# A change to a kernel

A Trainium2 kernel in raw Bass for eight cores. Each change is traced through the code before it is run; then its result is given, and at the end why.

## The inputs

From the reference program:

~~~python
kernel_name = 'mk_prb_d1_jaxref_1024_2764e6'
~~~

The reference program's inputs, by name, type and shape, before any split over the cores:

~~~text
L0_attn_x: float32 [8, 4096, 1024]
L0_attn_W_in: float32 [4192, 1024]
L0_attn_W_dt: float32 [2048, 64]
L0_attn_b_dt: float32 [2048]
L0_attn_A_log: float32 [2048, 16]
L0_attn_D: float32 [2048]
L0_attn_conv_w: float32 [2048, 1, 4]
L0_attn_conv_b: float32 [2048]
L0_attn_W_out: float32 [1024, 2048]
L0_attn_ln_g: float32 [1024]
L0_attn_ln_b: float32 [1024]
L0_ffn_CB: float32 [1024, 1024]
L0_ffn_SCB: float32 [1024]
L0_ffn_bias: float32 [1024]
~~~

## The kernel

This version passes the check below. Parts that the changes do not touch are left out, as marked.

~~~python
import math
import numpy as np
from contextlib import ExitStack
import concourse.bass as bass
import concourse.mybir as mybir
from concourse.bass_utils import run_bass_kernel_spmd
F32 = mybir.dt.float32
F32R = mybir.dt.float32r
BF16 = mybir.dt.bfloat16
AF = mybir.ActivationFunctionType
ALU = mybir.AluOpType
L, D, DI, NS, RK = 4096, 1024, 2048, 16, 64
NJ = DI // 128
NK = D // 128
T = 1024
NW = L // T
NTB = T // 128
NSTEP = NW * NJ
NG = NSTEP * NS
NB = NG // 4
EPS = 1e-5
def build_nc():
# ... lines 23 to 28 left out
    Wx = din("Wx", [NJ, 128, NK * 128])
    Wz = din("Wz", [NJ, 128, NK * 128])
    Wpre_in = din("Wpre_in", [128, NK * 96])
    Wdt_in = din("Wdt_in", [RK, DI])
    WoU = din("WoU", [6, 128, 8 * 512])
# ... lines 34 to 39 left out
    lnrow = din("lnrow", [4, D])
    out = nc.dram_tensor("out", [L, D], F32, kind="ExternalOutput").ap()
    h_WoU = dscr("h_WoU", [6, 128, 8 * 512], BF16)
    h_xnT = dscr("h_xnT", [128, NK, L], BF16)
    h_C = dscr("h_C", [NW, NS, T], BF16)
    h_yg = dscr("h_yg", [128, NJ, L], BF16)
    stk = ExitStack()
    ent = stk.enter_context
    with stk:
        def sem(name):
            return ent(nc.semaphore(name))
        def sb(name, shape, dtype):
# ... lines 52 to 71 stand in the diff
        qO = [sem("qOa"), sem("qOb"), sem("qOc")]
        qWT = sem("qWT")
        A_neg = sb("A_neg", [128, NJ * NS], F32)
# ... lines 75 to 81 stand in the diff
        identb = sb("identb", [128, 128], BF16)
        cns = sb("cns", [128, 4], F32)
        lng = sb("lng", [128, D], F32)
        lnb = sb("lnb", [128, D], F32)
# ... lines 86 to 97 stand in the diff
        st1 = sb("st1", [128, NW * NTB, 4], F32)
        dtp = [sb("dtp_a", [RK, T], BF16), sb("dtp_b", [RK, T], BF16)]
        Cev = sb("Cev", [80, 128], BF16)
        Btn = [sb("Btn_a", [128, NTB, NS], BF16), sb("Btn_b", [128, NTB, NS], BF16)]
        BD = sb("BD", [128, NS, NTB, 128], BF16)
        xs = sb("xs", [128, T + 4], F32R)
# ... lines 104 to 120 stand in the diff
        rr = sb("rr", [128, D], F32)
        ff = sb("ff", [128, D], F32)
        st2 = sb("st2", [128, 8], F32)
        pXt = [ent(nc.psum_tensor("pX_a", [128, T], F32)), ent(nc.psum_tensor("pX_b", [128, T], F32))]
        pYt = ent(nc.psum_tensor("pY_t", [128, T], F32))
        pM = ent(nc.psum_tensor("pM_t", [128, T], F32))
        M0, M1 = pM[:, 0:512], pM[:, 512:1024]
# ... lines 128 to 133 left out
        def o_step(s):
            return s - NJ if NJ <= s < NSTEP else None
        def ln2_step(s):
            q = o_step(s - 1)
            return q // 2 if q is not None and q % 2 == 1 else None
        NOQ = (NW - 1) * NJ
# ... lines 140 to 149 stand in the diff
            else:
                eng.wait_ge(qX1[2], 16 * (i - NTB + 1))
        def T_wait(eng, i):
            if i < NTB:
                eng.wait_ge(qT[i % 2], 16 * (i // 2 + 1))
            else:
                eng.wait_ge(qT[0], 16 * (NTB // 2 + i - NTB + 1))
# ... lines 157 to 162 left out
        def x2_wait(eng, i):
            if i < NOT:
                eng.wait_ge(qX2[0], 16 * (i + 1))
            else:
                k = i - NOT
                eng.wait_ge(qX2[k % 2], 16 * ((NOT if k % 2 == 0 else 0) + k // 2 + 1))
# ... lines 169 to 177 left out
        def _(sync):
            sync.dma_start(out=identf[:], in_=ident).then_inc(qC, 16)
            sync.dma_start(out=A_neg[:], in_=A_logr).then_inc(qC, 16)
            sync.dma_start(out=convw[:], in_=convw_c).then_inc(qC, 16)
            sync.dma_start(out=convb[:], in_=convb_c).then_inc(qC, 16)
            sync.dma_start(out=bdt[:], in_=bdt_c).then_inc(qC, 16)
# ... lines 184 to 191 stand in the diff
                if i + 2 < NTB:
                    sync.dma_start(out=xin_of(i)[:], in_=x[tok(i + 2), :]).then_inc(qX1[i % 2], 16)
                T_wait(sync, i)
# ... lines 195 to 211 stand in the diff
                else:
                    sync.wait_ge(qWS, 16 * 6)
                src = h_WoU[u % 6].rearrange("p (k o) -> p k o", o=512)
                sync.dma_start(out=wo[u % 2][:], in_=src).then_inc(qWO[u % 2], 16)
            for s in range(-1, NSTEP):
# ... lines 217 to 225 stand in the diff
                    if i > NTB:
                        sync.wait_ge(pLN, i)
                        sync.wait_ge(qXS[1], 16 * (i - NTB))
# ... lines 229 to 252 stand in the diff
                q = o_step(s)
                if q is not None:
                    wo_load(3 * q + 2)
# ... lines 256 to 261 stand in the diff
            sync.wait_ge(pX, NG)
            for u in range(4):
                sync.dma_start(out=wo_tail(u), in_=h_WoU[u].rearrange("p (k o) -> p k o", o=512)).then_inc(qWT, 16)
            for k in range(NTB):
                i = NOT + k
                sync.wait_ge(vO, k + 1)
                sync.dma_start(out=out[tok(i), :], in_=out_tail[k % 2][:]).then_inc(qO[k % 2], 16)
            sync.wait_ge(qO[2], 16 * NOT)
# ... lines 270 to 272 left out
        def _(tensor):
            tensor.wait_ge(qCW, 32)
            tensor.wait_ge(vC, 1)
            def ln_small(i):
                src = xnT[:, :, tok(i)] if i < NTB else xnTt[:]
# ... lines 278 to 289 left out
            def do_X(g):
# ... lines 291 to 294 left out
                if s % NJ == 0:
                    if w == 0:
                        tensor.wait_ge(vBD, n + 1)
                    else:
                        tensor.wait_ge(gBD, (w - 1) * NS + n + 1)
                if g >= 2:
                    tensor.wait_ge(vS, g - 1)
                for tb in range(NTB):
                    ins = tensor.matmul(pXt[g % 2][:, tok(tb)], dtuT[s % 2][:, tb, :], BD[:, n, tb, :], start=True, stop=True)
                ins.then_inc(pX, 1)
            def do_y(b):
                s, q = divmod(b, 4)
# ... lines 307 to 316 stand in the diff
                        hs = slice(h * 512, (h + 1) * 512)
                        ins = tensor.matmul(pYt[:, hs], identb[:], hb[b % 2][:, k, hs], start=False, stop=(q == 3 and k == 3))
                ins.then_inc(pY, 1)
            for s in range(-1, NSTEP):
                w, j = divmod(s, NJ)
                p = s + 1
                pw, pj = divmod(p, NJ)
                q = o_step(s)
                more = p < NSTEP
# ... lines 326 to 336 stand in the diff
                                tensor.wait_ge(aOY, o_step(s - 1) + 1)
                            elif s >= 0:
# ... lines 339 to 347 stand in the diff
                        tensor.wait_ge(gK, p + 1)
                        tensor.wait_ge(aXS, p + 1)
                        for h in range(2):
                            for k in range(4):
                                ins = tensor.matmul((M0, M1)[h], kdiag[:, k, :], xs[:, h * 512 + k:h * 512 + k + 512], start=(k == 0), stop=(k == 3))
                        ins.then_inc(pCV, 1)
                    if more and n == 6:
                        tensor.wait_ge(aU, p + 1)
                        if pj == 0:
                            tensor.wait_ge(aSM, NTB * (pw + 1))
                        for h in range(2):
                            ins = tensor.matmul((M0, M1)[h], Wdt[:, tok(pj)], dtp[pw % 2][:, h * 512:(h + 1) * 512], start=True, stop=True)
# ... lines 360 to 393 stand in the diff
            tensor.wait_ge(aOY, NOQ)
            tensor.wait_ge(aOF, NOQ)
            tensor.wait_ge(vS, NG)
            for k in range(NTB):
                i = NOT + k
                po, pf = pO_tail[k % 2]
# ... lines 400 to 402 left out
                for h in range(2):
                    hs = slice(h * 512, (h + 1) * 512)
                    for jj in range(NJ):
                        ins = tensor.matmul(po[:, hs], ygt_tail[k % 2][:, jj, :], wo_tail(3 * h + jj // 8)[:, jj % 8, :], start=(jj == 0), stop=(jj == 15))
                ins.then_inc(pT, 1)
                if k >= 2:
                    tensor.wait_ge(vT2, k - 1)
                for h in range(2):
                    hs = slice(h * 512, (h + 1) * 512)
                    for kk in range(NK):
                        ins = tensor.matmul(pf[:, hs], xnT[:, kk, tok(k)], wo_tail(3 * h + 2)[:, kk, :], start=(kk == 0), stop=(kk == 7))
# ... lines 414 to 423 stand in the diff
            def rstd(dst, src, mid, eps, done, k):
                scalar.activation(out=mid, in_=src, func=AF.Ln, scale=cns[:, 0:1], bias=eps).then_inc(done, 1)
                scalar.wait_ge(done, 2 * k + 1)
                scalar.activation(out=dst, in_=mid, func=AF.Exp, scale=-0.5).then_inc(done, 1)
            def rstd1(i):
                scalar.activation(out=st[:, 4:5], in_=st[:, 3:4], func=AF.Ln, scale=cns[:, 0:1], bias=cns[:, 1:2]).then_inc(aRS, 1)
                scalar.wait_ge(aRS, 2 * i + 1)
# ... lines 431 to 433 left out
            def ln_small(i):
# ... lines 435 to 437 left out
                scalar.copy(out=dtp[wb][:, tok(i % NTB)], in_=ps[0:RK, 0:128])
                if i >= 1:
                    scalar.wait_ge(qCS, 16 * i)
                scalar.copy(out=Cev[64:80, :], in_=ps[64:80, 0:128])
                scalar.copy(out=Btn[wb][:, i % NTB, :], in_=ps[:, 128:144]).then_inc(aSM, 1)
            for i in range(NTB):
# ... lines 444 to 450 stand in the diff
                    ln_small(i - 1)
# ... lines 452 to 457 stand in the diff
                pw, pj = divmod(p, NJ)
                more = p < NSTEP
                qp = o_step(s - 1)
                t1 = ln1_step(s)
                ts = lnsmall_step(s)
                t2 = ln2_step(s)
                for n in range(NS):
# ... lines 465 to 539 stand in the diff
                scalar.wait_ge(vR, k + 1)
                stats(out_tail[k % 2][:], st2, nst).then_inc(aS2, 1)
                nst += 1
                scalar.wait_ge(vT2, k + 1)
                rstd(st2[:, 5:6], st2[:, 3:4], st2[:, 4:5], cns[:, 1:2], aR2, NOT + k)
        @block.vector
        def _(vector):
            vector.memset(cns[:, 0:1], 1.0 / D)
            vector.memset(cns[:, 1:2], EPS)
# ... lines 549 to 560 stand in the diff
            vector.tensor_scalar(out=A_neg[:], in0=A_neg[:], scalar1=-1.0, scalar2=None, op0=ALU.mult).then_inc(vC, 1)
            tiny = 0
            for i in range(NTB):
                vector.wait_ge(aST, i + 1)
                vector.tensor_scalar(out=st[:, 2:3], in0=st[:, 0:1], scalar1=-1.0 / D, scalar2=None, op0=ALU.mult).then_inc(vK, 1)
                tiny += 1
# ... lines 567 to 579 left out
            def scan(g):
                s, n = divmod(g, NS)
                w, j = divmod(s, NJ)
                b = g // 4
                vector.wait_ge(pX, g + 1)
                vector.wait_ge(aE, g + 1)
                if n % 4 == 0:
                    if b >= 2:
                        vector.wait_ge(pY, b - 1)
# ... lines 589 to 595 stand in the diff
                w, j = divmod(s, NJ)
                vector.wait_ge(vS, 4 * b + 4)
                if w + 1 < NW:
# ... lines 599 to 613 stand in the diff
                po, pf = pO_tail[k % 2]
                xr, rt = xres_tail[k % 2], out_tail[k % 2]
                if k >= 2:
                    vector.wait_ge(qO[k % 2], 16 * (k // 2))
                elif k == 0:
                    vector.wait_ge(qO[2], 16 * NOT)
# ... lines 620 to 643 left out
                vector.scalar_tensor_tensor(out=rt[:], in0=rt[:], scalar=st2[:, 5:6], in1=ff[:],
                                            op0=ALU.mult, op1=ALU.add).then_inc(vK, 1)
                small += 1
                vector.wait_ge(vK, small)
                vector.wait_ge(gXB, k + 1)
                vector.tensor_tensor(out=rt[:], in0=rt[:], in1=xr[:], op=ALU.add).then_inc(vO, 1)
        @block.gpsimd
        def _(gpsimd):
# ... lines 652 to 672 stand in the diff
                p = s + 1
# ... lines 674 to 752 stand in the diff
                    gpsimd.dma_start(out=out[tok(t2), :], in_=rr[:]).then_inc(qO[2], 16)
                if t1 is not None:
                    gpsimd.wait_ge(aRS, 2 * t1 + 2)
                    gpsimd.wait_ge(gTI, t1 - NTB + 1)
                    T_wait(gpsimd, t1 - 1)
                    gpsimd.tensor_copy(out=st1[:, t1, 1:2], in_=st[:, 2:3])
                    gpsimd.tensor_scalar(out=xn[:], in0=xin[:], scalar1=st[:, 2:3], scalar2=st1[:, t1, 0:1],
                                         op0=ALU.add, op1=ALU.mult).then_inc(gXN, 1)
                if q is not None and q % 2 == 0:
                    i = q // 2
                    if i >= 1:
                        gpsimd.wait_ge(gO, i)
                    gpsimd.dma_start(out=xres[:], in_=x[tok(i), :]).then_inc(qX2[0], 16)
                nx = ln1_step(s + 1)
                if nx is not None:
# ... lines 768 to 782 stand in the diff
                i = NOT + k
                if k >= 2:
                    gpsimd.wait_ge(pT, 2 * k - 3)
                gpsimd.dma_start(out=ygt_tail[k % 2], in_=h_yg[:, :, tok(i)]).then_inc(qYT[k % 2], 16)
                if k == 0:
                    gpsimd.wait_ge(gO, NOT)
# ... lines 789 to 809 left out
        hs = slice(h * 512, (h + 1) * 512)
# ... lines 811 to 842 left out
~~~

## The check

Each version is built for the chip and then run in the instruction-level simulator with its race detector on. The run must end, and the outputs must be finite and agree with the reference within bounds. A version can fail by a data race, a semaphore race, a deadlock, NaN or inf, wrong values, a read of memory that it has not written, or a refusal by the build. The simulator fills memory that was never written with NaN and refuses most reads of bytes that still belong to an earlier tile.

## Change 1, to the kernel above

~~~diff
--- before.py
+++ after.py
@@ -52,20 +52,19 @@
             return ent(nc.sbuf_tensor(name, shape, dtype))
         pX, pY, pXS, pCV, pDT, pLN, pZ, pOU, pT = [sem(n) for n in (
             "pX", "pY", "pXS", "pCV", "pDT", "pLN", "pZ", "pOU", "pT")]
-        aC, aE, aXS, aU, aDT, aZ, aYS, aOY, aOF, aST, aRS, aSM, aS2, aR2, aSQ, aV = [sem(n) for n in (
-            "aC", "aE", "aXS", "aU", "aDT", "aZ", "aYS", "aOY", "aOF", "aST", "aRS", "aSM", "aS2", "aR2", "aSQ", "aV")]
+        aC, aE, aXS, aU, aDT, aZ, aYS, aOY, aOF, aST, aRS, aSM, aS2, aR2, aSQ, aV, aFR = [sem(n) for n in (
+            "aC", "aE", "aXS", "aU", "aDT", "aZ", "aYS", "aOY", "aOF", "aST", "aRS", "aSM", "aS2", "aR2", "aSQ", "aV", "aFR")]
         vC, vS, vK, vH, vTI, vXN, vBD, vR, vT2, vO = [sem(n) for n in (
             "vC", "vS", "vK", "vH", "vTI", "vXN", "vBD", "vR", "vT2", "vO")]
-        gK, gHU, gDT, gDTU, gYG, gBD, gTI, gXN, gR, gT2, gO, gSEQ, gXB = [sem(n) for n in (
-            "gK", "gHU", "gDT", "gDTU", "gYG", "gBD", "gTI", "gXN", "gR", "gT2", "gO", "gSEQ", "gXB")]
-        qC, qCW, qWS, qXW, qCS, qXL = [sem(n) for n in ("qC", "qCW", "qWS", "qXW", "qCS", "qXL")]
+        gK, gHU, gDT, gDTU, gYG, gBD, gTI, gXN, gR, gT2, gO, gSEQ, gXB, gFF, gLN, gDD = [sem(n) for n in (
+            "gK", "gHU", "gDT", "gDTU", "gYG", "gBD", "gTI", "gXN", "gR", "gT2", "gO", "gSEQ", "gXB", "gFF", "gLN", "gDD")]
+        qC, qCW, qWS, qXW, qCS, qXL, qLN, qWx, qWz, qYS = [sem(n) for n in (
+            "qC", "qCW", "qWS", "qXW", "qCS", "qXL", "qLN", "qWx", "qWz", "qYS")]
         qX1 = [sem("qX1a"), sem("qX1b"), sem("qX1c")]
         qT = [sem("qTa"), sem("qTb")]
         qXS = [sem("qXSa"), sem("qXSb")]
-        qW = [sem("qWa"), sem("qWb")]
-        qCB = [sem("qCBa"), sem("qCBb")]
+        qCB = [sem("qCBa"), sem("qCBb"), sem("qCBc"), sem("qCBd")]
         qDT = [sem("qDTa"), sem("qDTb")]
-        qYS = [sem("qYSa"), sem("qYSb")]
         qWO = [sem("qWOa"), sem("qWOb")]
         qYT = [sem("qYTa"), sem("qYTb")]
         qX2 = [sem("qX2a"), sem("qX2b")]
@@ -75,7 +74,6 @@
         convw = sb("convw", [128, NJ * 4], F32)
         convb = sb("convb", [128, NJ], F32)
         bdt = sb("bdt", [128, NJ], F32)
-        bdt60 = sb("bdt60", [128, NJ], F32)
         Dcol = sb("Dcol", [128, NJ], F32)
         Dhl = sb("Dhl", [128, NJ, 2], BF16)
         identf = sb("identf", [128, 128], F32)
@@ -86,12 +84,11 @@
         scb = sb("scb", [128, D], F32)
         Wpre = sb("Wpre", [128, NK, 96], BF16)
         Wdt = sb("Wdt", [RK, DI], BF16)
-        wx = [sb("wx_a", [128, NK, 128], BF16), sb("wx_b", [128, NK, 128], BF16)]
-        wz = [sb("wz_a", [128, NK, 128], BF16), sb("wz_b", [128, NK, 128], BF16)]
+        wx = sb("wx", [128, NK, 128], BF16)
+        wz = sb("wz", [128, NK, 128], BF16)
         wo = [sb("wo_a", [128, 8, 512], BF16), sb("wo_b", [128, 8, 512], BF16)]
         xin = sb("xin", [128, D], F32)
         xn = sb("xn", [128, D], BF16)
-        junk = sb("junk", [128, D], BF16)
         xnT = sb("xnT", [128, NK, T], BF16)
         xnTt = sb("xnTt", [128, NK, 128], BF16)
         st = sb("st", [128, 8], F32)
@@ -104,17 +101,16 @@
         hist = sb("hist", [128, NJ, 4], F32R)
         kdiag = sb("kdiag", [128, 4, 128], F32R)
         ddiag = [sb("ddiag_a", [128, 2, 128], BF16), sb("ddiag_b", [128, 2, 128], BF16)]
-        ut = [sb("ut_a", [128, T], BF16), sb("ut_b", [128, T], BF16)]
+        ut = sb("ut", [128, T], BF16)
         dt = [sb("dt_a", [128, T], BF16), sb("dt_b", [128, T], BF16)]
         dtu = sb("dtu", [128, T], BF16)
         dtuT = [sb("dtuT_a", [128, NTB, 128], BF16), sb("dtuT_b", [128, NTB, 128], BF16)]
         sz = [sb("sz_a", [128, T], BF16), sb("sz_b", [128, T], BF16)]
-        dA = [sb("dA_" + c, [128, T], F32) for c in "abcd"]
+        dA = [sb("dA_" + c, [128, T], F32) for c in "abc"]
         hb = [sb("hb_a", [128, 4, T], BF16), sb("hb_b", [128, 4, T], BF16)]
         carry = sb("carry", [128, NJ * NS], BF16)
-        Cbc = [sb("Cbc_a", [128, 4, T], BF16), sb("Cbc_b", [128, 4, T], BF16)]
+        Cbc = sb("Cbc", [128, NS, T], BF16)
         ysb = sb("ysb", [128, T], F32)
-        yg = [sb("yg_a", [128, T], BF16), sb("yg_b", [128, T], BF16)]
         ygt = sb("ygt", [128, NJ, 128], BF16)
         xnt = sb("xnt", [128, NK, 128], BF16)
         xres = sb("xres", [128, D], F32)
@@ -140,10 +136,12 @@
         NOT = NOQ // 2
         def tok(i):
             return slice(i * 128, (i + 1) * 128)
+        def h_C_of(i):
+            return h_C[i // NTB][:, tok(i % NTB)]
         def xin_of(i):
             return (xin, xres)[i % 2] if i < NTB else xin
         def xn_of(i):
-            return (xn, yg[0])[i % 2] if i < NTB else xn
+            return (xn, sz[0])[i % 2] if i < NTB else xn
         def x1_wait(eng, i):
             if i < NTB:
                 eng.wait_ge(qX1[i % 2], 16 * (i // 2 + 1))
@@ -184,8 +182,6 @@
             sync.dma_start(out=Dcol[:], in_=D_c).then_inc(qC, 16)
             for i in range(2):
                 sync.dma_start(out=xin_of(i)[:], in_=x[tok(i), :]).then_inc(qX1[i % 2], 16)
-            for r, dst in enumerate((lng, lnb, scb, ff)):
-                sync.dma_start(out=dst[:], in_=lnrow[r:r + 1, :].to_broadcast([128, D])).then_inc(qC, 16)
             for i in range(NTB):
                 sync.wait_ge(vXN, i + 1)
                 sync.dma_start_transpose(out=xnT[:, :, tok(i)], in_=xn_of(i)[:]).then_inc(qT[i % 2], 16)
@@ -195,17 +191,16 @@
                 sync.dma_start(out=h_xnT[:, :, tok(i)], in_=xnT[:, :, tok(i)]).then_inc(qXS[0], 16)
                 if i >= 1:
                     sync.wait_ge(aSM, i)
-                    sync.dma_start(out=h_C[(i - 1) // NTB][:, tok((i - 1) % NTB)], in_=Cev[64:80, :]).then_inc(qCS, 16)
+                    sync.dma_start(out=h_C_of(i - 1), in_=Cev[64:80, :]).then_inc(qCS, 16)
             sync.wait_ge(aSM, NTB)
-            sync.dma_start(out=h_C[0][:, tok(NTB - 1)], in_=Cev[64:80, :]).then_inc(qCS, 16)
-            def cbc_load(b):
-                w, q = b // (4 * NJ), b % 4
-                if b % (4 * NJ) == 0:
+            sync.dma_start(out=h_C_of(NTB - 1), in_=Cev[64:80, :]).then_inc(qCS, 16)
+            def cbc_load(w, q):
+                if q == 0:
                     sync.wait_ge(qCS, 16 * NTB * (w + 1))
-                if b >= 2:
-                    sync.wait_ge(vH, b - 1)
+                if w >= 1:
+                    sync.wait_ge(vH, 4 * (NJ * w - 1) + q + 1)
                 src = h_C[w][4 * q:4 * q + 4, :].unsqueeze(0).to_broadcast([128, 4, T])
-                sync.dma_start(out=Cbc[b % 2][:], in_=src).then_inc(qCB[b % 2], 16)
+                sync.dma_start(out=Cbc[:, 4 * q:4 * q + 4, :], in_=src).then_inc(qCB[q], 16)
             def wo_load(u):
                 if u >= 2:
                     sync.wait_ge(pOU, u - 1)
@@ -217,9 +212,10 @@
                 w, j = divmod(s, NJ)
                 p = s + 1
                 if s == -1:
-                    cbc_load(0)
-                if s >= 0:
-                    cbc_load(4 * s + 1)
+                    for q in range(4):
+                        cbc_load(0, q)
+                if s >= 1 and j == 0:
+                    cbc_load(w, 3)
                 i = ln1_step(s - 1)
                 if i is not None:
                     sync.wait_ge(gXN, i - NTB + 1)
@@ -229,24 +225,17 @@
                     sync.dma_start_transpose(out=xnTt[:], in_=xn[:]).then_inc(qT[0], 16)
                     T_wait(sync, i)
                     sync.dma_start(out=h_xnT[:, :, tok(i)], in_=xnTt[:]).then_inc(qXS[1], 16)
-                if s >= 0:
-                    cbc_load(4 * s + 2)
+                if j == NJ - 1 and 0 <= s and w + 1 < NW:
+                    cbc_load(w + 1, 0)
+                    cbc_load(w + 1, 1)
+                if i is not None:
+                    sync.wait_ge(aSM, i + 1)
+                    sync.dma_start(out=h_C_of(i), in_=Cev[64:80, :]).then_inc(qCS, 16)
                 if p < NSTEP:
                     sync.wait_ge(gDTU, p + 1)
                     if p >= 2:
                         sync.wait_ge(pX, 16 * (p - 1))
                     sync.dma_start_transpose(out=dtuT[p % 2][:], in_=dtu[:]).then_inc(qDT[p % 2], 16)
-                if s >= 0:
-                    cbc_load(4 * s + 3)
-                if i is not None:
-                    sync.wait_ge(aSM, i + 1)
-                    sync.dma_start(out=h_C[i // NTB][:, tok(i % NTB)], in_=Cev[64:80, :]).then_inc(qCS, 16)
-                if j == NJ - 2 and 0 <= s and w + 1 < NW:
-                    sync.wait_ge(pZ, p + 1)
-                    sync.wait_ge(qXS[1], 16 * NTB * (w + 1))
-                    sync.dma_start(out=xnT[:], in_=h_xnT[:, :, (w + 1) * T:(w + 2) * T]).then_inc(qXW, 16)
-                if 0 <= s and 4 * s + 4 < NB:
-                    cbc_load(4 * s + 4)
                 if s == NJ - 1:
                     wo_load(0)
                     wo_load(1)
@@ -256,6 +245,12 @@
                     if q + 1 < NOQ:
                         wo_load(3 * q + 3)
                         wo_load(3 * q + 4)
+                if j == NJ - 1 and 0 <= s and w + 1 < NW:
+                    cbc_load(w + 1, 2)
+                if j == NJ - 2 and 0 <= s and w + 1 < NW:
+                    sync.wait_ge(pZ, p + 1)
+                    sync.wait_ge(qXS[1], 16 * NTB * (w + 1))
+                    sync.dma_start(out=xnT[:], in_=h_xnT[:, :, (w + 1) * T:(w + 2) * T]).then_inc(qXW, 16)
             for u in (4, 5):
                 sync.wait_ge(pOU, 3 * NOQ)
                 sync.dma_start(out=wo_tail(u), in_=h_WoU[u].rearrange("p (k o) -> p k o", o=512)).then_inc(qWT, 16)
@@ -307,10 +302,11 @@
                 if q == 0:
                     if s >= 1:
                         tensor.wait_ge(aYS, s)
+                    tensor.wait_ge(gDD, s + 1)
                     for h in range(2):
                         hs = slice(h * 512, (h + 1) * 512)
                         for r in range(2):
-                            tensor.matmul(pYt[:, hs], ddiag[s % 2][:, r, :], ut[s % 2][:, hs], start=(r == 0), stop=False)
+                            tensor.matmul(pYt[:, hs], ddiag[s % 2][:, r, :], ut[:, hs], start=(r == 0), stop=False)
                 tensor.wait_ge(vH, b + 1)
                 for k in range(4):
                     for h in range(2):
@@ -326,11 +322,9 @@
                 for n in range(NS):
                     if 0 <= 16 * s + n + 1 < NG:
                         do_X(16 * s + n + 1)
-                    if s >= 0 and n % 4 == 1 and 4 * s + n // 4 >= 1:
-                        do_y(4 * s + n // 4 - 1)
                     if more and n in (0, 1, 2):
                         if n == 0:
-                            tensor.wait_ge(qW[p % 2], 32 * (p // 2 + 1))
+                            tensor.wait_ge(qWx, 16 * (p + 1))
                             if pw >= 1 and pj == 0:
                                 tensor.wait_ge(qXW, 16 * pw)
                             if o_step(s - 1) is not None:
@@ -339,9 +333,9 @@
                                 tensor.wait_ge(aZ, p)
                         if n == 1 and o_step(s - 1) is not None:
                             tensor.wait_ge(aOF, o_step(s - 1) + 1)
+                        h = 0 if n == 0 else 1
                         for k in range(*((0, 8), (0, 4), (4, 8))[n]):
-                            h = 0 if n == 0 else 1
-                            ins = tensor.matmul((M0, M1)[h], wx[p % 2][:, k, :], xnT[:, k, h * 512:(h + 1) * 512], start=(k == 0), stop=(k == NK - 1))
+                            ins = tensor.matmul((M0, M1)[h], wx[:, k, :], xnT[:, k, h * 512:(h + 1) * 512], start=(k == 0), stop=(k == NK - 1))
                         if n == 2:
                             ins.then_inc(pXS, 1)
                     if more and n == 4:
@@ -360,34 +354,38 @@
                         ins.then_inc(pDT, 1)
                     i = lnsmall_step(s)
                     if n == 7 and i is not None:
-                        tensor.wait_ge(aDT, p + 1)
+                        if more:
+                            tensor.wait_ge(aFR, p + 1)
                         ln_small(i)
                     if more and n in (8, 9, 10):
                         if n == 8:
-                            tensor.wait_ge(aDT, p + 1)
+                            tensor.wait_ge(qWz, 16 * (p + 1))
+                            tensor.wait_ge(aFR, p + 1)
                             if i is not None:
                                 tensor.wait_ge(aSM, i + 1)
                         h = 0 if n == 8 else 1
                         for k in range(*{8: (0, 8), 9: (0, 4), 10: (4, 8)}[n]):
-                            ins = tensor.matmul((M0, M1)[h], wz[p % 2][:, k, :], xnT[:, k, h * 512:(h + 1) * 512], start=(k == 0), stop=(k == NK - 1))
+                            ins = tensor.matmul((M0, M1)[h], wz[:, k, :], xnT[:, k, h * 512:(h + 1) * 512], start=(k == 0), stop=(k == NK - 1))
                         if n == 10:
                             ins.then_inc(pZ, 1)
-                    if q is not None and n in (12, 13, 14, 15):
-                        if n == 12:
+                    if q is not None and n in (11, 12, 13, 14):
+                        if n == 11:
                             if more:
                                 tensor.wait_ge(aZ, p + 1)
                             yt_wait(tensor, q // 2)
                             tensor.wait_ge(qXL, 16 * (q // 2 + 1))
-                        u = 3 * q + {12: 0, 13: 1, 14: 1, 15: 2}[n]
+                        u = 3 * q + {11: 0, 12: 1, 13: 2, 14: 2}[n]
                         tensor.wait_ge(qWO[u % 2], 16 * (u // 2 + 1))
-                        for k in range(*{12: (0, 8), 13: (0, 4), 14: (4, 8), 15: (0, 8)}[n]):
-                            if n == 15:
+                        for k in range(*{11: (0, 8), 12: (0, 8), 13: (0, 4), 14: (4, 8)}[n]):
+                            if n >= 13:
                                 ins = tensor.matmul(M1, xnt[:, k, :], wo[u % 2][:, k, :], start=(k == 0), stop=(k == 7))
                             else:
                                 jj = k + 8 * (u % 3)
                                 ins = tensor.matmul(M0, ygt[:, jj, :], wo[u % 2][:, k, :], start=(jj == 0), stop=(jj == 15))
                         if n != 13:
                             ins.then_inc(pOU, 1)
+                    if s >= 0 and n % 4 == 1 and 4 * s + n // 4 >= 1:
+                        do_y(4 * s + n // 4 - 1)
             do_y(NB - 1)
             tensor.wait_ge(qWT, 16 * 6)
             tensor.wait_ge(aYS, NSTEP)
@@ -414,10 +412,10 @@
                 ins.then_inc(pT, 1)
         @block.scalar
         def _(scalar):
-            scalar.wait_ge(qC, 16 * 10)
+            scalar.wait_ge(qC, 16 * 6)
             scalar.wait_ge(vC, 1)
             scalar.activation(out=A_neg[:], in_=A_neg[:], func=AF.Exp).then_inc(aC, 1)
-            def stats(src, dst, k):
+            def stats(src, dst, k, junk=xn):
                 scalar.activation(out=junk[:], in_=src, func=AF.Square, accum_out=dst[:, 1:2]).then_inc(aSQ, 1)
                 scalar.wait_ge(aSQ, k + 1)
                 return scalar.activation(out=junk[:], in_=src, func=AF.Identity, accum_out=dst[:, 0:1])
@@ -444,7 +442,9 @@
                 x1_wait(scalar, i)
                 if i >= 1:
                     scalar.wait_ge(vXN, i)
-                stats(xin_of(i)[:], st, i).then_inc(aST, 1)
+                if i >= 2:
+                    T_wait(scalar, i - 2)
+                stats(xin_of(i)[:], st, i, xn_of(i)).then_inc(aST, 1)
                 scalar.wait_ge(vTI, i + 1)
                 rstd1(i)
                 if i >= 1:
@@ -452,6 +452,7 @@
             ln_small(NTB - 1)
             scalar.wait_ge(vC, 2)
             nst = NTB
+            last_T = NTB - 2
             for s in range(-1, NSTEP + 1):
                 w, j = divmod(s, NJ)
                 p = s + 1
@@ -465,75 +466,76 @@
                     g = 16 * s + n
                     if 0 <= g < NG:
                         if n == 0:
-                            scalar.wait_ge(gDT, 2 * s + 2)
-                        if g >= 4:
-                            scalar.wait_ge(vS, g - 3)
-                        scalar.activation(out=dA[g % 4][:], in_=dt[s % 2][:], func=AF.Exp,
+                            scalar.wait_ge(gDT, s + 1)
+                        if g >= 3:
+                            scalar.wait_ge(vS, g - 2)
+                        scalar.activation(out=dA[g % 3][:], in_=dt[s % 2][:], func=AF.Exp,
                                           scale=A_neg[:, j * NS + n:j * NS + n + 1]).then_inc(aE, 1)
+                    if n == 1 and qp is not None:
+                        scalar.wait_ge(pOU, 3 * qp + 2)
+                        if qp >= 1:
+                            scalar.wait_ge(gR, qp)
+                        scalar.activation(out=ff[:, 0:512], in_=M0, func=AF.Identity, scale=st1[:, qp // 2, 2:3],
+                                          bias=st1[:, qp // 2, 1:2]).then_inc(aOY, 1)
                     if n == 2 and qp is not None:
-                        h = qp % 2
-                        hs = slice(h * 512, (h + 1) * 512)
-                        scalar.wait_ge(pOU, 3 * qp + 2)
-                        if qp >= 2:
-                            scalar.wait_ge(qO[2], 16 * (qp // 2))
-                        scalar.activation(out=rr[:, hs], in_=M0, func=AF.Identity, scale=st1[:, qp // 2, 2:3],
-                                          bias=st1[:, qp // 2, 1:2]).then_inc(aOY, 1)
-                    if n == 3 and qp is not None:
-                        h = qp % 2
-                        hs = slice(h * 512, (h + 1) * 512)
                         scalar.wait_ge(pOU, 3 * qp + 3)
-                        if qp >= 2:
-                            scalar.wait_ge(gO, qp // 2)
-                        scalar.copy(out=ff[:, hs], in_=M1).then_inc(aOF, 1)
-                    if n == 5 and s >= 1:
+                        if qp >= 1:
+                            scalar.wait_ge(gFF, qp)
+                        scalar.copy(out=ff[:, 512:1024], in_=M1).then_inc(aOF, 1)
+                    if n == 4 and s >= 1:
                         scalar.wait_ge(pY, 4 * s)
+                        scalar.wait_ge(aDT, min(s + 1, NSTEP))
                         if s >= 2:
                             scalar.wait_ge(gYG, s - 1)
                         scalar.copy(out=ysb[:], in_=pYt[:]).then_inc(aYS, 1)
-                    if n == 6 and more:
+                    if n == 5 and more:
                         scalar.wait_ge(pXS, p + 1)
                         if p >= 1:
                             scalar.wait_ge(pCV, p)
                             scalar.wait_ge(gHU, p)
                         scalar.copy(out=xs[:, 3:3 + T], in_=pM[:]).then_inc(aXS, 1)
-                    if n == 7 and t2 is not None:
-                        scalar.wait_ge(gR, t2 + 1)
+                    if n == 6 and t2 is not None:
+                        scalar.wait_ge(gR, 2 * t2 + 2)
+                        T_wait(scalar, last_T)
                         stats(rr[:], st2, nst).then_inc(aS2, 1)
                         nst += 1
-                    if n == 8 and more:
+                    if n == 7 and more:
                         scalar.wait_ge(pCV, p + 1)
-                        if p >= 2:
-                            scalar.wait_ge(pY, 4 * (p - 2) + 1)
-                            scalar.wait_ge(gDTU, p - 1)
-                        scalar.activation(out=ut[p % 2][:], in_=pM[:], func=AF.Silu,
+                        if p >= 1:
+                            scalar.wait_ge(pY, 4 * (p - 1) + 1)
+                            scalar.wait_ge(gDTU, p)
+                        scalar.activation(out=ut[:], in_=pM[:], func=AF.Silu,
                                           bias=convb[:, pj:pj + 1]).then_inc(aU, 1)
-                    if n == 10 and more:
+                    if n == 9 and more:
                         scalar.wait_ge(pDT, p + 1)
-                        if p >= 2:
-                            scalar.wait_ge(gDTU, p - 1)
+                        if s >= 1:
+                            scalar.wait_ge(gYG, s)
+                        scalar.activation(out=ysb[:], in_=pM[:], func=AF.Abs, bias=bdt[:, pj:pj + 1]).then_inc(aV, 1)
                         if p >= 1:
                             scalar.wait_ge(qDT[(p - 1) % 2], 16 * ((p - 1) // 2 + 1))
-                        scalar.activation(out=dtu[:], in_=pM[:], func=AF.Relu,
-                                          bias=bdt60[:, pj:pj + 1]).then_inc(aV, 1)
+                        scalar.activation(out=dtu[:], in_=pM[:], func=AF.Relu, bias=bdt[:, pj:pj + 1]).then_inc(aFR, 1)
+                    if n == 10 and more:
                         scalar.wait_ge(aV, 2 * p + 1)
-                        scalar.activation(out=pM[:], in_=pM[:], func=AF.Exp, bias=bdt[:, pj:pj + 1]).then_inc(aV, 1)
+                        scalar.activation(out=ysb[:], in_=ysb[:], func=AF.Exp, scale=-1.0).then_inc(aV, 1)
                         scalar.wait_ge(aV, 2 * p + 2)
-                        scalar.activation(out=dt[p % 2][:], in_=pM[:], func=AF.Ln, bias=cns[:, 2:3]).then_inc(aDT, 1)
-                    if n == 11 and ts is not None:
+                        scalar.activation(out=dt[p % 2][:], in_=ysb[:], func=AF.Ln, bias=cns[:, 2:3]).then_inc(aDT, 1)
+                    if n == 10 and ts is not None:
                         ln_small(ts)
+                    if n == 11 and t2 is not None:
+                        scalar.wait_ge(gT2, t2 + 1)
+                        rstd(st2[:, 5:6], st2[:, 3:4], st2[:, 4:5], st1[:, t2, 3:4], aR2, t2)
                     if n == 12 and t1 is not None:
                         x1_wait(scalar, t1)
+                        T_wait(scalar, last_T)
                         stats(xin[:], st, nst).then_inc(aST, 1)
                         nst += 1
-                    if n == 13 and t2 is not None:
-                        scalar.wait_ge(gT2, t2 + 1)
-                        rstd(st2[:, 5:6], st2[:, 3:4], st2[:, 4:5], st1[:, t2, 3:4], aR2, t2)
-                    if n == 14 and more:
+                        last_T = t1
+                    if n == 13 and more:
                         scalar.wait_ge(pZ, p + 1)
                         if p >= 2:
-                            scalar.wait_ge(gYG, p - 1)
+                            scalar.wait_ge(qYS, 16 * (p - 1))
                         scalar.activation(out=sz[p % 2][:], in_=pM[:], func=AF.Silu).then_inc(aZ, 1)
-                    if n == 15 and t1 is not None:
+                    if n == 14 and t1 is not None:
                         scalar.wait_ge(gTI, t1 - NTB + 1)
                         rstd1(t1)
             for k in range(NTB):
@@ -549,12 +551,9 @@
             vector.memset(cns[:, 2:3], 1.0)
             vector.memset(cns[:, 3:4], math.log(EPS))
             vector.memset(hist[:].bitcast(F32).rearrange("p a b -> p (a b)"), 0.0)
-            vector.wait_ge(qC, 16 * 10)
+            vector.wait_ge(qC, 16 * 6)
             vector.tensor_copy(out=identb[:], in_=identf[:])
-            vector.tensor_copy(out=Dhl[:, :, 0], in_=Dcol[:])
-            vector.tensor_scalar(out=bdt60[:], in0=bdt[:], scalar1=60.0, scalar2=None, op0=ALU.subtract)
-            vector.tensor_scalar(out=scb[:], in0=scb[:], scalar1=1.0 / 127.0, scalar2=None, op0=ALU.mult)
-            vector.tensor_tensor(out=lnb[:], in0=lnb[:], in1=ff[:], op=ALU.add).then_inc(vC, 1)
+            vector.tensor_copy(out=Dhl[:, :, 0], in_=Dcol[:]).then_inc(vC, 1)
             vector.wait_ge(vC, 1)
             vector.tensor_tensor(out=Dhl[:, :, 1], in0=Dcol[:], in1=Dhl[:, :, 0], op=ALU.subtract)
             vector.wait_ge(aC, 1)
@@ -589,7 +588,7 @@
                     if w >= 1:
                         vector.wait_ge(vK, tiny + b - 4 * NJ + 1)
                 first = 0.0 if w == 0 else carry[:, j * NS + n:j * NS + n + 1]
-                vector.tensor_tensor_scan(out=hb[b % 2][:, n % 4, :], data0=dA[g % 4][:], data1=pXt[g % 2][:],
+                vector.tensor_tensor_scan(out=hb[b % 2][:, n % 4, :], data0=dA[g % 3][:], data1=pXt[g % 2][:],
                                           initial=first, op0=ALU.mult, op1=ALU.add).then_inc(vS, 1)
             def times_C(b):
                 s, q = divmod(b, 4)
@@ -599,15 +598,17 @@
                     c0 = j * NS + 4 * q
                     vector.tensor_copy(out=carry[:, c0:c0 + 4], in_=hb[b % 2][:, :, T - 1]).then_inc(vK, 1)
                     vector.wait_ge(vK, tiny + b + 1)
-                vector.wait_ge(qCB[b % 2], 16 * (b // 2 + 1))
+                if j == 0:
+                    vector.wait_ge(qCB[q], 16 * (w + 1))
                 vector.tensor_tensor(out=hb[b % 2][:].rearrange("p a b -> p (a b)"),
                                      in0=hb[b % 2][:].rearrange("p a b -> p (a b)"),
-                                     in1=Cbc[b % 2][:].rearrange("p a b -> p (a b)"), op=ALU.mult).then_inc(vH, 1)
+                                     in1=Cbc[:, 4 * q:4 * q + 4, :].rearrange("p a b -> p (a b)"), op=ALU.mult).then_inc(vH, 1)
             for g in range(NG):
                 scan(g)
                 if g % 4 == 0 and g >= 4:
                     times_C(g // 4 - 1)
             times_C(NB - 1)
+            vector.wait_ge(gLN, 1)
             small = tiny + NB - 4 * NJ
             for k in range(NTB):
                 i = NOT + k
@@ -652,21 +653,29 @@
             gpsimd.dma_start(out=Wpre[:], in_=Wpre_in.rearrange("p (k c) -> p k c", c=96)).then_inc(qCW, 16)
             gpsimd.dma_start(out=Wdt[:], in_=Wdt_in).then_inc(qCW, 16)
             seq = 0
-            def w_load(p):
-                if p >= 2:
-                    gpsimd.wait_ge(pZ, p - 1)
-                j = p % NJ
-                gpsimd.dma_start(out=wx[p % 2][:], in_=Wx[j].rearrange("p (k c) -> p k c", c=128)).then_inc(qW[p % 2], 16)
-                gpsimd.dma_start(out=wz[p % 2][:], in_=Wz[j].rearrange("p (k c) -> p k c", c=128)).then_inc(qW[p % 2], 16)
+            def wx_load(p):
+                if p >= 1:
+                    gpsimd.wait_ge(pXS, p)
+                gpsimd.dma_start(out=wx[:], in_=Wx[p % NJ].rearrange("p (k c) -> p k c", c=128)).then_inc(qWx, 16)
+            def wz_load(p):
+                if p >= 1:
+                    gpsimd.wait_ge(pZ, p)
+                gpsimd.dma_start(out=wz[:], in_=Wz[p % NJ].rearrange("p (k c) -> p k c", c=128)).then_inc(qWz, 16)
+            def build_BD(s, n0, n1):
+                w = s // NJ
+                for n in range(n0, n1):
+                    gpsimd.wait_ge(pX, 16 * s + n + 1)
+                    gpsimd.tensor_tensor(out=BD[:, n, :, :], in0=identb[:].unsqueeze(1).to_broadcast([128, NTB, 128]),
+                                         in1=Btn[(w + 1) % 2][:, :, n].unsqueeze(2).to_broadcast([128, NTB, 128]),
+                                         op=ALU.mult).then_inc(gBD, 1)
             def row_stats(t, done):
                 gpsimd.tensor_scalar(out=t[:, 2:3], in0=t[:, 0:1], scalar1=-1.0 / D, scalar2=0.0,
                                      op0=ALU.mult, op1=ALU.add).then_inc(gSEQ, 1)
                 gpsimd.wait_ge(gSEQ, seq + 1)
                 gpsimd.tensor_scalar(out=t[:, 3:4], in0=t[:, 0:1], scalar1=t[:, 2:3], scalar2=t[:, 1:2],
                                      op0=ALU.mult, op1=ALU.add).then_inc(done, 1)
-            w_load(0)
-            for u in range(6):
-                gpsimd.dma_start(out=h_WoU[u], in_=WoU[u]).then_inc(qWS, 16)
+            wx_load(0)
+            wz_load(0)
             gpsimd.wait_ge(vC, 2)
             for s in range(-1, NSTEP + 1):
                 w, j = divmod(s, NJ)
@@ -674,79 +683,88 @@
                 pw, pj = divmod(p, NJ)
                 more = p < NSTEP
                 q = o_step(s)
+                qp = o_step(s - 1)
                 t1 = ln1_step(s)
                 t2 = ln2_step(s)
+                turn = j == NJ - 1 and 0 <= s and w + 1 < NW
                 if more:
                     if p >= 1:
                         gpsimd.wait_ge(pCV, p)
                     gpsimd.tensor_tensor(out=kdiag[:], in0=identf[:].unsqueeze(1).to_broadcast([128, 4, 128]),
                                          in1=convw[:, 4 * pj:4 * pj + 4].unsqueeze(2).to_broadcast([128, 4, 128]), op=ALU.mult)
+                    if p >= 1:
+                        gpsimd.wait_ge(gHU, p)
+                    gpsimd.tensor_copy(out=xs[:, 0:3], in_=hist[:, pj, 0:3]).then_inc(gK, 1)
                     if p >= 2:
                         gpsimd.wait_ge(pY, 4 * (p - 2) + 1)
                     gpsimd.tensor_tensor(out=ddiag[p % 2][:], in0=identb[:].unsqueeze(1).to_broadcast([128, 2, 128]),
-                                         in1=Dhl[:, pj, :].unsqueeze(2).to_broadcast([128, 2, 128]), op=ALU.mult)
-                    if p >= 1:
-                        gpsimd.wait_ge(gHU, p)
-                    gpsimd.tensor_copy(out=xs[:, 0:3], in_=hist[:, pj, 0:3]).then_inc(gK, 1)
-                if p + 1 < NSTEP:
-                    w_load(p + 1)
-                if t2 is not None:
-                    gpsimd.wait_ge(aOY, 2 * t2 + 2)
-                    x2_wait(gpsimd, t2)
-                    gpsimd.tensor_tensor(out=rr[:], in0=xres[:], in1=rr[:], op=ALU.add).then_inc(gR, 1)
+                                         in1=Dhl[:, pj, :].unsqueeze(2).to_broadcast([128, 2, 128]), op=ALU.mult).then_inc(gDD, 1)
+                if qp is not None:
+                    i, h = divmod(qp, 2)
+                    hs = slice(h * 512, (h + 1) * 512)
+                    x2_wait(gpsimd, i)
+                    if h == 0 and i >= 1:
+                        gpsimd.wait_ge(qO[2], 16 * i)
+                    gpsimd.wait_ge(aOY, qp + 1)
+                    gpsimd.tensor_tensor(out=rr[:, hs], in0=xres[:, hs], in1=ff[:, 0:512], op=ALU.add).then_inc(gR, 1)
+                    gpsimd.wait_ge(aOF, qp + 1)
+                    gpsimd.tensor_tensor(out=ff[:, 512:1024], in0=ff[:, 512:1024], in1=scb[:, hs], op=ALU.mult)
+                    gpsimd.wait_ge(gR, qp + 1)
+                    gpsimd.tensor_tensor(out=xres[:, hs], in0=xres[:, hs], in1=lnb[:, hs], op=ALU.add).then_inc(gSEQ, 1)
+                    seq += 1
+                    gpsimd.wait_ge(gSEQ, seq)
+                    gpsimd.tensor_tensor(out=xres[:, hs], in0=xres[:, hs], in1=ff[:, 512:1024], op=ALU.add).then_inc(gFF, 1)
                 if more:
                     gpsimd.wait_ge(gK, p + 1)
                     gpsimd.wait_ge(aXS, p + 1)
                     gpsimd.tensor_copy(out=hist[:, pj, 0:3], in_=xs[:, T:T + 3]).then_inc(gHU, 1)
+                if p + 1 < NSTEP:
+                    wx_load(p + 1)
+                if turn:
+                    build_BD(s, 0, 2)
                 if 1 <= s:
                     gpsimd.wait_ge(aYS, s)
                     gpsimd.wait_ge(aZ, s)
-                    if s >= 3:
-                        gpsimd.wait_ge(qYS[(s - 1) % 2], 16 * ((s - 1) // 2))
                     pv = s - 1
                     vw, vj = divmod(pv, NJ)
-                    gpsimd.tensor_tensor(out=yg[pv % 2][:], in0=ysb[:], in1=sz[pv % 2][:], op=ALU.mult).then_inc(gYG, 1)
+                    gpsimd.tensor_tensor(out=sz[pv % 2][:], in0=ysb[:], in1=sz[pv % 2][:], op=ALU.mult).then_inc(gYG, 1)
                     gpsimd.wait_ge(gYG, s)
-                    gpsimd.dma_start(out=h_yg[:, vj, vw * T:(vw + 1) * T], in_=yg[pv % 2][:]).then_inc(qYS[pv % 2], 16)
+                    gpsimd.dma_start(out=h_yg[:, vj, vw * T:(vw + 1) * T], in_=sz[pv % 2][:]).then_inc(qYS, 16)
                 if q is not None and q % 2 == 0:
                     i = q // 2
                     if i >= 1:
                         gpsimd.wait_ge(pOU, 3 * q)
                     if i % NTB == 0:
-                        gpsimd.wait_ge(qYS[0], 16 * (NJ // 2) * (i // NTB + 1))
-                        gpsimd.wait_ge(qYS[1], 16 * (NJ // 2) * (i // NTB + 1))
+                        gpsimd.wait_ge(qYS, 16 * NJ * (i // NTB + 1))
                     if i == 0:
                         gpsimd.wait_ge(qXS[0], 16 * NTB)
                     gpsimd.dma_start(out=ygt[:], in_=h_yg[:, :, tok(i)]).then_inc(qYT[0], 16)
                     gpsimd.dma_start(out=xnt[:], in_=h_xnT[:, :, tok(i)]).then_inc(qXL, 16)
+                if turn:
+                    build_BD(s, 2, 5)
                 if t2 is not None:
                     gpsimd.wait_ge(aS2, t2 + 1)
                     row_stats(st2, gT2)
                     seq += 1
                 if more:
                     gpsimd.wait_ge(aDT, p + 1)
-                    gpsimd.tensor_scalar(out=dt[p % 2][:], in0=dt[p % 2][:], scalar1=60.0, scalar2=None,
-                                         op0=ALU.min).then_inc(gDT, 1)
-                    gpsimd.wait_ge(gDT, 2 * p + 1)
                     gpsimd.tensor_tensor(out=dt[p % 2][:], in0=dt[p % 2][:], in1=dtu[:], op=ALU.add).then_inc(gDT, 1)
-                    gpsimd.wait_ge(gDT, 2 * p + 2)
-                    gpsimd.tensor_tensor(out=dtu[:], in0=dt[p % 2][:], in1=ut[p % 2][:], op=ALU.mult).then_inc(gDTU, 1)
+                    gpsimd.wait_ge(gDT, p + 1)
+                    gpsimd.tensor_tensor(out=dtu[:], in0=dt[p % 2][:], in1=ut[:], op=ALU.mult).then_inc(gDTU, 1)
                 if t1 is not None:
                     gpsimd.wait_ge(aST, t1 + 1)
                     row_stats(st, gTI)
                     seq += 1
+                if turn:
+                    build_BD(s, 5, 9)
                 if t2 is not None:
-                    gpsimd.wait_ge(aOF, 2 * t2 + 2)
-                    gpsimd.tensor_tensor(out=ff[:], in0=ff[:], in1=scb[:], op=ALU.mult)
-                    gpsimd.tensor_tensor(out=xres[:], in0=xres[:], in1=lnb[:], op=ALU.add)
                     gpsimd.wait_ge(aR2, 2 * t2 + 2)
+                    gpsimd.wait_ge(gFF, 2 * t2 + 2)
                     gpsimd.tensor_scalar(out=rr[:], in0=rr[:], scalar1=st2[:, 2:3], scalar2=st2[:, 5:6],
                                          op0=ALU.add, op1=ALU.mult).then_inc(gSEQ, 1)
                     gpsimd.wait_ge(gSEQ, seq + 1)
                     gpsimd.tensor_tensor(out=rr[:], in0=rr[:], in1=lng[:], op=ALU.mult).then_inc(gSEQ, 1)
-                    gpsimd.wait_ge(gSEQ, seq + 2)
-                    gpsimd.tensor_tensor(out=rr[:], in0=rr[:], in1=ff[:], op=ALU.add).then_inc(gSEQ, 1)
-                    seq += 3
+                    seq += 2
                     gpsimd.wait_ge(gSEQ, seq)
                     gpsimd.tensor_tensor(out=rr[:], in0=rr[:], in1=xres[:], op=ALU.add).then_inc(gO, 1)
                     gpsimd.wait_ge(gO, t2 + 1)
@@ -768,15 +786,22 @@
                     if nx > NTB:
                         gpsimd.wait_ge(gXN, nx - NTB)
                     gpsimd.dma_start(out=xin[:], in_=x[tok(nx), :]).then_inc(qX1[2], 16)
-                if j == NJ - 1 and 0 <= s and w + 1 < NW:
-                    gpsimd.wait_ge(aSM, NTB * (w + 2))
-                    for n in range(NS):
-                        gpsimd.wait_ge(pX, 16 * s + n + 1)
-                        gpsimd.tensor_tensor(out=BD[:, n, :, :], in0=identb[:].unsqueeze(1).to_broadcast([128, NTB, 128]),
-                                             in1=Btn[(w + 1) % 2][:, :, n].unsqueeze(2).to_broadcast([128, NTB, 128]),
-                                             op=ALU.mult).then_inc(gBD, 1)
-            gpsimd.wait_ge(qYS[0], 16 * (NSTEP // 2))
-            gpsimd.wait_ge(qYS[1], 16 * (NSTEP // 2))
+                if p + 1 < NSTEP:
+                    wz_load(p + 1)
+                if s in (1, 3, 5, 7, 9, 11):
+                    u = s // 2
+                    gpsimd.dma_start(out=h_WoU[u], in_=WoU[u]).then_inc(qWS, 16)
+                if s == 2:
+                    for r, dst in enumerate((lng, lnb, scb, ff)):
+                        gpsimd.dma_start(out=dst[:], in_=lnrow[r:r + 1, :].to_broadcast([128, D])).then_inc(qLN, 16)
+                if s == 4:
+                    gpsimd.wait_ge(qLN, 16 * 4)
+                    gpsimd.tensor_scalar(out=scb[:], in0=scb[:], scalar1=1.0 / 127.0, scalar2=0.0, op0=ALU.mult, op1=ALU.add)
+                    gpsimd.tensor_tensor(out=lnb[:], in0=lnb[:], in1=ff[:], op=ALU.add).then_inc(gLN, 1)
+                    gpsimd.wait_ge(gLN, 1)
+                if turn:
+                    build_BD(s, 9, NS)
+            gpsimd.wait_ge(qYS, 16 * NSTEP)
             gpsimd.wait_ge(pY, NB)
             gpsimd.wait_ge(pOU, 3 * NOQ)
             for k in range(NTB):
~~~

### Trace

1. Hunks in diff order.
- Semaphores: adds aFR, gFF, gLN, gDD, qLN, qWx, qWz, one qYS, two more qCB (now four); drops the pairs qW and qYS.
- SBUF: drops bdt60, junk, second wx/wz/ut, both yg, `dA_d`; Cbc becomes [128,16,T].
- Helpers: h_C_of; the odd startup xn tile moves from yg[0] to sz[0].
- sync: lnrow loads leave; cbc_load works per window and quarter; h_C store precedes the dtuT transpose; xnT reload goes last.
- tensor: do_y moves to the slot's end and waits gDD; aFR releases pM; output projection uses n=11..14.
- scalar: dA modulo 3; ff halves hold both projections; ysb is the softplus temporary; junk is xn.
- vector: qC 96, four-quarter Cbc, gLN before the tail.
- gpsimd: split weight loads, per-half residual, in-place sz, late lnrow/WoU loads, BD build in pieces without the aSM wait.

2. Space and counts. Cbc grows from 16384 to 32768 bytes per partition, +16384. Removed are four 2048-byte tiles (8192), dA_d 4096, yg 4096 and bdt60 64, in all 16448. Net is 64 bytes less. qC now receives ident, A_neg, convw, convb, bdt and Dcol: six, matching `16 * 6`. vC's first increment sits on the Dhl copy, and the second stays on A_neg.

3. Is the Cbc reload safe? For w=1, q=0 the wait is vH 61, and block 60 is the last reader of quarter 0 in window 0. Quarter 3 waits 64. The reader waits `qCB[q], 16 * (w + 1)` at j=0, and each quarter has its own semaphore. At s=15, quarters 0 and 1 precede the dtuT transpose for p=16; they need vH 62, hence scan 248, which uses dtuT[15] only. Quarter 2 comes after that transpose, and quarter 3 at s=16 needs scan 256, whose dtuT has been issued. No cycle.

4. cbc_load(1,0) at s=15 also waits qCS 256, ahead of that step's h_C store. Could a window-1 tile still be unstored? ln1_step is left out. However, the passing code waits qXS[1] 128 at s=14 on the same queue that issues those stores, so all eight tiles have passed sync's tile block by s=14. Their h_C stores belong to the same steps. Closed.

5. The h_C store now waits aSM i+1 before dtuT[p] is issued. If ln_small(i) runs in the same step s, tensor does it at n=7 and scalar at n=10, while dtuT[p] is first needed at n=15 by `do_X(16 * s + n + 1)`. No cycle then. The definition of lnsmall_step is left out; a definition one step later would hang, since n=15 would be stuck. The printed tensor code, with xnTt transposed in the same sync step, fits the same step.

6. BD build without aSM. Before build_BD(15, 0, 2) reads Btn[1], it waits pX 241. The matmul for g=240 is issued at s=14, n=15, after tensor's `wait_ge(aSM, i + 1)` at n=8 of the tile steps. With step 4's schedule the last tile is covered. Overwrite: `pX, 16 * s + n + 1` follows the last reader of BD[n]. Progress: the pieces need PE slots n=0, n=3, n=7 and n=14. The third follows gDTU; the last comes after gXN and wz_load.

7. pM and softplus. Abs and Relu read pM; Relu raises aFR, and tensor n=7/8 waits aFR p+1. Abs precedes Relu on strict-FIFO ScalarE (the Trainium skill describes that queue). Exp waits aV 2p+1, Ln waits 2p+2. relu(x) + ln(1+exp(-|x|)) is softplus, and gpsimd adds dtu after aDT. ysb is protected: Abs waits gYG s, and the y copy waits aDT s+1. Dropping the clamp at 60 loses nothing, as exp(-|x|) cannot exceed 1.

8. Single ut: Silu for p=16 at s=15 waits pY 61 (the ddiag matmuls of step 15) and gDTU 16. do_y(60) comes at the end of n=5, before tensor waits aU at n=6, so no hang. gDD 16 for that call is raised during gpsimd step 14.

9. sz in place: silu for p waits qYS 16(p-1), the store of p-2. Are two stores under one semaphore ambiguous? The DMA notes of the Trainium skill warn against counts shared by DMAs in flight. Store s is issued after aZ s, whose silu already waited for all earlier stores. Only the final pair, at s=63 and s=64, can overlap, and the wait that follows is for the full total 1024. At s=16 the wait 256 equals all sixteen issued stores. The startup use of sz[0] (tile 7) ends before xnT is read by the first z matmul, which gates silu 0 through pZ.

10. xn as junk: stats at n=6 and n=12 wait T_wait(last_T), initially tile 6, the last startup tile in xn. last_T becomes t1 at n=12, and sync transposes that tile early in the next step. gpsimd writes xn only after aRS of that tile, later than both stats. Startup stats wait tile i-2, and the vector write follows aST.

11. Residual halves. ff[:,0:512] is rewritten after gR qp, the upper half after gFF qp. `rr[:, hs]` for h=0 waits qO[2] 16*i. xres is read into rr, gR qp+1 is awaited, then it is updated; gSEQ separates the two updates. seq grows by one per half, one per row_stats and two in the finish, matching the increments. stats waits gR 2*t2+2 and the final sum waits gFF 2*t2+2.

12. Output projection: n=11 waits aZ p+1, raised by scalar n=13, which needs scans through 16s+10 and pZ, all issued by tensor n=10. u takes 0,1,2,2; pOU rises at 11, 12 and 14, three per q. wo_load(3q+2) needs 3q+1, raised at n=11, before n=13 reads it. M1 is released by aOF at n=1, M0 by aOY at n=0.

13. Weights: wx_load(p+1) waits pXS p+1, wz_load(p+1) waits pZ p+1; each has one load in flight, and qWx and qWz count by 16. dA modulo 3 waits vS g-2, the scan of g-3. WoU writes end at s=11, and wo_load(0) at s=15 waits qWS 96. lnrow lands behind qLN 64, is adjusted at s=4, is first used on gpsimd at s=17, and vector waits gLN 1. Scalar's first ff write, also at s=17, follows through gDT.

14. Tail aliases (wo_tail, ygt_tail, out_tail) are left out, so their names cannot be checked. Printed waits such as pY NB and pX NG remain.

15. No fault follows from the printed lines. The riskiest access is the Btn read in the early build_BD, closed by tensor's aSM wait ahead of pX 241. The residual doubt is the hidden step schedule of step 5 and the tail aliases. The forecast is a pass.

Verdict before the run: it passes the check (chance of passing: 80 in 100).

### Result

The version passed the check. It also gave the right result on a Trainium2 chip.

## Why change 1 passed

A near version failed with a data race:

~~~text
RaceCondition: Single-core race (core 0)
WRITE(ysb) without proper synchronization with prior op READ(ysb) which is Pool instruction #1221, but this WRITE is only synchronized with Pool instructions through #1220.
Prior Instruction I-30537 :  PL TensorTensor out=[dt.bfloat16@sz_a_set:[[1024, 128], [1, 1024]]] in=[dt.float32@ysb_set:[[1024, 128], [1, 1024]], dt.bfloat16@sz_a_set:[[1024, 128], [1, 1024]]] op=AluOpType.mult  update:S[gYG]++1
Current Instruction I-23147 : ACT TensorCopy out=[dt.float32@ysb_set:[[1024, 128], [1, 1024]]] in=[dt.float32@pY_t_set:[[1024, 128], [1, 1024]]]  update:S[aYS]++1
~~~

From that version to this one:

~~~diff
--- before.py
+++ after.py
@@ -486,4 +486,6 @@
                         scalar.wait_ge(pY, 4 * s)
                         scalar.wait_ge(aDT, min(s + 1, NSTEP))
+                        if s >= 2:
+                            scalar.wait_ge(gYG, s - 1)
                         scalar.copy(out=ysb[:], in_=pYt[:]).then_inc(aYS, 1)
                     if n == 5 and more:
~~~

The place most easily broken is `ysb`, now both the copy of `pYt` and the softplus temporary. Gpsimd reads it in `in0=ysb[:], in1=sz[pv % 2][:]`, raising gYG. In ordinary steps Abs, waiting `gYG, s`, already orders that read before the next step's copy. At s=63 `more` is false, so no Abs runs; the previous one, at s=62, waited gYG 62. At s=64 the copy therefore needs its own `scalar.wait_ge(gYG, s - 1)`, that is gYG 63.

The near version lacks that line. Its remaining `aDT, min(s + 1, NSTEP)` counts scalar's own work and orders no Pool read. The latest Pool count that scalar has met by then is gFF 47, at n=2 of s=64. That add stands directly before the multiply of gpsimd step 63, which fits "through #1220" against #1221. The multiply at pv=62 uses `sz[0]`, matching `sz_a` in the message. The message names the pair; that it is step 63 against step 64 is read from the code. The rule, from the message, is that a write needs a wait covering the earlier read on another engine. The passing kernel carries the line in both versions. The version also ran correctly on the chip.

The trace in hindsight. The forecast was right. Step 7 reached the buffer but closed it by waits that fall short at s=64: "the y copy waits aDT s+1" becomes aDT 64 at s=64, and never orders the Pool read; the deciding wait, `gYG, s - 1`, went unmentioned, as did the missing Abs at s=63. Step 9 reaches a true conclusion by a false reason: "whose silu already waited for all earlier stores". aZ s is the silu of p=s-1, which waits qYS 16(s-2) and so leaves out the store of pv=s-2. For s up to 63 aYS s closes it, since that copy follows the silu of p=s, which waits 16(s-1). Steps 4 to 6 rested partly on the left-out step schedule, and step 14 on left-out aliases; the pass settles those doubts for the check.

To carry over. When a tile gains a second use whose wait happens to cover an older reuse, check the final trips where that second use is guarded off, and find the wait that still orders the other engine's last read before the next write.
